# A change to a kernel

A Trainium2 kernel in Tile. Each change is traced through the code before it is run; then its result is given, and at the end why.

## The inputs

From the reference program:

~~~python
kernel_name = 'mk_pixart_seq_d1_seqx_r2_87c654'
~~~

The reference program's inputs, by name, type and shape:

~~~text
x: float32 [16, 224, 512]
cond_1024: float32 [16, 512]
ctx_1024: float32 [16, 750, 512]
L0_xcond_W_mod: float32 [512, 3072]
L0_xcond_b_mod: float32 [3072]
L0_xcond_W_qkv: float32 [512, 1536]
L0_xcond_b_qkv: float32 [1536]
L0_xcond_W_proj: float32 [512, 512]
L0_xcond_b_proj: float32 [512]
L0_xcond_W_qc: float32 [512, 512]
L0_xcond_b_qc: float32 [512]
L0_xcond_W_kvc: float32 [512, 1024]
L0_xcond_b_kvc: float32 [1024]
L0_xcond_W_cproj: float32 [512, 512]
L0_xcond_b_cproj: float32 [512]
L0_xcond_W_mlp1: float32 [512, 2048]
L0_xcond_b_mlp1: float32 [2048]
L0_xcond_W_mlp2: float32 [2048, 512]
L0_xcond_b_mlp2: float32 [512]
~~~

## The kernel

This version passes the check below. Parts that the changes do not touch are left out, as marked.

~~~python
from contextlib import ExitStack
import concourse.bass as bass
import concourse.tile as tile
from concourse import mybir
from concourse.masks import make_identity
from concourse._compat import with_exitstack
F32 = mybir.dt.float32
AF = mybir.ActivationFunctionType
ALU = mybir.AluOpType
AX = mybir.AxisListType
PSUM = bass.MemoryType.PSUM
EPS = 1e-6
# ... lines 13 to 36 left out
):
    nc = tc.nc
    B, N, H = x.shape
    S = context.shape[1]
    MLP = w_mlp1.shape[1]
    P = 128
    NH = 16
    HD = H // NH
    KC = H // P
    NF = MLP // P
    HG = P // HD
    TP = 112
    TC = N // TP
    CP = 125
    CC = S // CP
    CH = CC // 2
    PB = 2
    NP = B // PB
# ... lines 55 to 60 stand in the diff
    small = ctx.enter_context(tc.tile_pool(name="small", bufs=4))
    dram = ctx.enter_context(tc.tile_pool(name="dram", bufs=1, space=bass.MemoryType.DRAM))
    ident = const.tile([P, P], F32, name="ident")
    make_identity(nc, ident)
    eps = const.tile([P, 1], F32, name="eps")
    nc.gpsimd.memset(eps, EPS)
    neghalf = const.tile([P, 4], F32, name="neghalf")
    nc.gpsimd.memset(neghalf, -0.5)
    ones = const.tile([P, P], F32, name="ones")
    nc.gpsimd.memset(ones, 1.0)
    nms = []
    for i in range(3):
        t = const.tile([TP, TC, HG, HD], F32, name=f"nm{i}")
        nc.gpsimd.memset(t, 0.0)
        nms.append(t)
    o_mod, o_qkv = 0, 6 * KC
    o_qc = o_qkv + 3 * KC
    o_kvc = o_qc + KC
    o_mlp = o_kvc + 2 * KC
    nbias = o_mlp + NF
    brow = const.tile([nbias, P], F32, name="brow")
    for off, vec in ((o_mod, b_mod), (o_qkv, b_qkv), (o_qc, b_qc), (o_kvc, b_kvc), (o_mlp, b_mlp1)):
        rows = vec.shape[0] // P
        nc.scalar.dma_start(out=brow[off : off + rows, :], in_=vec.rearrange("(r p) -> r p", p=P))
    bcol = const.tile([P, nbias], F32, name="bcol")
    def bias_rows(pool, vec, rows, name):
        t = pool.tile([rows, vec.shape[0]], F32, name=name, bufs=1)
# ... lines 88 to 106 stand in the diff
        return tc.keep_in_program_order(nc.tensor.matmul(*args, **kw))
    def turn(*args):
        return tc.keep_in_program_order(nc.tensor.transpose(*args))
    class Norm:
        def __init__(self, outs, ins, rows):
            self.outs, self.ins, self.rows = outs, ins, rows
            self.mv = small.tile([P, 4, 2], F32, name="mv", bufs=6)
        def stats(self, i):
            r = self.rows
            st = small.tile([P, 6], F32, name="stats")
            nc.vector.bn_stats(st[:r], self.ins[i])
            nc.vector.bn_aggr(self.mv[:r, i, :], st[:r])
        def apply(self):
            r, n = self.rows, len(self.ins)
            rstd = small.tile([P, 4], F32, name="rstd")
            nb = small.tile([P, 4], F32, name="nb")
            nc.gpsimd.tensor_tensor(rstd[:r, :n], self.mv[:r, :n, 1], eps[:r].to_broadcast([r, n]), ALU.add)
            nc.gpsimd.tensor_tensor(rstd[:r, :n], rstd[:r, :n], neghalf[:r, :n], ALU.pow)
            for i in range(n):
                nc.gpsimd.tensor_scalar(
                    nb[:r, i : i + 1], self.mv[:r, i, 0:1], rstd[:r, i : i + 1], -1.0, ALU.mult, ALU.mult
                )
                nc.gpsimd.tensor_scalar(
                    self.outs[i], self.ins[i], rstd[:r, i : i + 1], nb[:r, i : i + 1], ALU.mult, ALU.add
                )
        def all(self):
# ... lines 133 to 215 stand in the diff
            ALU.mult, ALU.add,
        )
    def transpose_pair(pool, psum, xn, p, i_shift, i_scale, k):
        ps = psum.tile([P, 512], F32, name="mm")
        for t in range(PT):
            turn(ps[:, t * TP : (t + 1) * TP], xn[t // TC][:, t % TC, k * P : (k + 1) * P], ident[:TP, :TP])
        xt = pool.tile([P, PN], F32, name="xt", bufs=2 * KC)
        for j in range(PB):
            modulate(ps[:, j * N : (j + 1) * N], xt[:, j * N : (j + 1) * N], PB * p + j, k, i_shift, i_scale)
        return xt
    def max_rows(pool, psum, nm):
        ps = psum.tile([P, 512], F32, name="mm")
        for c in range(TC):
            turn(ps[:, c * TP : (c + 1) * TP], nm[:, c].rearrange("p s d -> p (s d)"), ident[:TP, :TP])
        row = pool.tile([P, N], F32, name="mrow", bufs=2)
        nc.vector.tensor_copy(row, ps[:, :N])
        return row
    def weights_t(pool, psum, row, q_ap, k_ap, chunks, rows, bufs):
        st = psum.tile([P, HG, 512], F32, name="sc")
# ... lines 235 to 242 left out
        for j, kc in enumerate(chunks):
# ... lines 244 to 248 left out
        pt = pool.tile([rows, HG, n * N], F32, name="pt", bufs=bufs)
        nc.scalar.activation(pt, st[:rows, :, : n * N], AF.Exp)
        return pt
    def values(o, pt, v_ap, chunks, rows, first, last):
        for j, kc in enumerate(chunks):
            for what in range(2):
                for s in range(HG):
                    lhs = v_ap(s, kc) if what == 0 else ones[:rows, :HD]
                    mm(
                        o[s * HD : (s + 1) * HD, what * N : (what + 1) * N], lhs,
                        pt[:, s, j * N : (j + 1) * N],
# ... lines 260 to 262 left out
    def normalize(pool, o, dst):
        rinv = pool.tile([P, N], F32, name="rinv", bufs=1)
        nc.vector.reciprocal(rinv, o[:, N : 2 * N])
        nc.vector.tensor_tensor(dst, o[:, :N], rinv, ALU.mult)
    def value_bias(pool, psum, w, vec, o_v, name):
        t = bias_rows(pool, vec, TP, name)
        ps = psum.tile([P, 512], F32, name="mm")
        for g in range(KC):
            rep = small.tile([P, TP], F32, name="rep", bufs=2)
            nc.vector.tensor_copy(rep, bcol[:, o_v + g : o_v + g + 1].to_broadcast([P, TP]))
            mm(ps[:TP, :H], rep, w[:, g, :], start=(g == 0), stop=(g == KC - 1))
        nc.vector.tensor_tensor(t, ps[:TP, :H], t, ALU.add)
        return t
# ... lines 276 to 292 stand in the diff
        xts = {}
        xns = {}
        norms = {}
        gate = {}
        def project_qk(p, m):
# ... lines 298 to 304 stand in the diff
            bm = bcol[:, o_qkv + m : o_qkv + m + 1]
            if m < KC:
                nc.vector.tensor_scalar(t, ps[:, :PN], bm, SCALE, ALU.add, ALU.mult)
            else:
                nc.scalar.activation(t, ps[:, :PN], AF.Identity, bias=bm)
            qk[p, m] = t
        def project_v(p, c):
# ... lines 312 to 318 stand in the diff
            nc.scalar.copy(t, ps[:TP, :H])
            vs[p, c] = t
        def fetch(p):
            for b in range(PB * p, PB * (p + 1)):
                xs[b] = load_x(sa, tokens(x, b), 6)
        def norm_begin(p):
            for b in range(PB * p, PB * (p + 1)):
                xns[b] = sa.tile([TP, TC, H], F32, name="xn", bufs=PB)
                norms[b] = Norm(
                    [xns[b][:, c, :] for c in range(TC)], [xs[b][:, c, :] for c in range(TC)], TP
                )
        def turn_x(p, k):
            xts.setdefault(p, []).append(
                transpose_pair(
                    sa, ps_mm, [xns[PB * p + j] for j in range(PB)], p, i_shift_a, i_scale_a, k
                )
            )
# ... lines 336 to 343 stand in the diff
        def at_slot(p, u, slot, f):
            if p < NP:
                plan.setdefault((p, u, slot), []).append(f)
# ... lines 347 to 356 stand in the diff
                    at_slot(p, 0, 0, lambda n=n: fetch(n))
                at_slot(p, 1, 0, lambda n=n: norm_begin(n))
                for t in range(PT):
                    at_slot(
                        p, 1 + t // 2, t % 2, lambda n=n, t=t: norms[PB * n + t // TC].stats(t % TC)
                    )
                for j in range(PB):
                    at_slot(p, 1 + j, 1, lambda n=n, j=j: norms[PB * n + j].apply())
                for k in range(KC):
                    at_slot(p, 4 + k // 3, 1 - k // 3, lambda n=n, k=k: turn_x(n, k))
                for t in range(PT):
                    at_slot(p, 5 + t // 2, t % 2, lambda n=n, t=t: project_v(n, t))
                at_slot(p, 7, 0, lambda n=n: project_qk(n, 0))
                at_slot(p, 7, 1, lambda n=n: project_qk(n, KC))
        def self_scores(p, g, j, nm):
            sc = ps_s.tile([P, HG, 512], F32, name="sc")
            for c in range(TC):
                for s in range(HG):
                    r = slice(s * HD, (s + 1) * HD)
                    lo = j * N + c * TP
# ... lines 377 to 385 left out
        def self_weights(p, g, j, row):
            return weights_t(
                sa, ps_s, row,
                lambda s: qk[p, g][s * HD : (s + 1) * HD, j * N : (j + 1) * N],
                lambda s, kc: qk[p, KC + g][
                    s * HD : (s + 1) * HD, j * N + kc * TP : j * N + (kc + 1) * TP
                ],
                range(TC), TP, 2,
            )
        def self_values(p, g, j, pt):
            o = ps_o.tile([P, 512], F32, name="o")
            values(
                o, pt, lambda s, kc: vs[p, j * TC + kc][:, (g * HG + s) * HD : (g * HG + s + 1) * HD],
                range(TC), TP, True, True,
            )
            if g == 0 and j == 0:
                at[p] = []
# ... lines 403 to 412 stand in the diff
        project_qk(0, KC)
        for t in range(PT):
            project_v(0, t)
        bproj = value_bias(sa, ps_mm, wproj, b_proj, o_qkv + 2 * KC, "bproj")
        units = [(p, g, j) for p in range(NP) for g in range(KC) for j in range(PB)]
        was = None
        for i, (p, g, j) in enumerate(units):
            u = g * PB + j
            nm = nms[i % 3]
            self_scores(p, g, j, nm)
            run(plan, (p, u, 0))
            if was:
                pt = self_weights(*was, row)
            row = max_rows(sa, ps_mm, nm)
            run(plan, (p, u, 1))
# ... lines 428 to 447 stand in the diff
        kt = {}
# ... lines 449 to 464 stand in the diff
            lo = (c % CH) * CP
# ... lines 466 to 482 stand in the diff
            if c == 0:
                vt[b] = ca.tile([CP, CC, H], F32, name="vt", bufs=2)
            ps = ps_mm.tile([P, 512], F32, name="mm")
# ... lines 486 to 492 stand in the diff
        def fetch(b):
            xs[b] = load_x(ca, x_self[b], 4)
        def norm_begin(b):
            xns[b] = ca.tile([TP, TC, H], F32, name="xn", bufs=1)
            norms[b] = Norm(
                [xns[b][:, c, :] for c in range(TC)], [xs[b][:, c, :] for c in range(TC)], TP
            )
        def turn_x(b, k):
            if k == 0:
                xt[b] = ca.tile([P, KC, N], F32, name="xt", bufs=2)
            ps = ps_mm.tile([P, 512], F32, name="mm")
            for i in range(2):
                for c in range(TC):
                    lo = i * N + c * TP
                    turn(ps[:, lo : lo + TP], xns[b][:, c, (k + i) * P : (k + i + 1) * P], ident[:TP, :TP])
            nc.scalar.copy(xt[b][:, k : k + 2, :], ps[:, : 2 * N].rearrange("p (k t) -> p k t", k=2))
        def project_q(b, m):
            ps = ps_mm.tile([P, 512], F32, name="mm")
            for k in range(KC):
                mm(
                    ps[:, :N], wqc[:, k, m * P : (m + 1) * P], xt[b][:, k, :],
                    start=(k == 0), stop=(k == KC - 1),
                )
# ... lines 516 to 575 stand in the diff
            values(
                o, pt, lambda s, kc: vt[b][:, kc, (g * HG + s) * HD : (g * HG + s + 1) * HD],
                (2 * n, 2 * n + 1), CP, n == 0, n == CH - 1,
            )
        class Late:
            def __init__(self, b, g, row):
                self.u, self.row, self.pts = (b, g), row, {}
            def weights(self, n):
                self.pts[n] = cross_weights_t(*self.u, n, self.row)
            def values(self, n):
                if n == 0:
                    self.o = ps_o.tile([P, 512], F32, name="o")
                cross_values(*self.u, n, self.o, self.pts.pop(n))
                if n == CH - 1:
                    b, g = self.u
# ... lines 591 to 616 stand in the diff
        late = None
        for i, (b, g) in enumerate(units):
            part = small.tile([TP, TC, HG, 2], F32, name="part")
            cross_max(b, g, 0, 0, part)
            run(plan, (b, g, 0))
            if late:
                late.weights(0)
# ... lines 624 to 626 left out
            if late:
                late.weights(1)
                late.values(0)
            cross_max(b, g, 1, 0, part)
            run(plan, (b, g, 3))
            if late:
                late.weights(2)
                late.values(1)
            cross_max(b, g, 1, 1, part)
# ... lines 636 to 712 stand in the diff
    "L0_xcond_W_proj", "L0_xcond_b_proj", "L0_xcond_W_qc", "L0_xcond_b_qc",
    "L0_xcond_W_kvc", "L0_xcond_b_kvc", "L0_xcond_W_cproj", "L0_xcond_b_cproj",
    "L0_xcond_W_mlp1", "L0_xcond_b_mlp1", "L0_xcond_W_mlp2", "L0_xcond_b_mlp2",
]
_OUTS = [((16, 224, 512), "float32")]
def kernel(**inputs):
# ... lines 719 to 725 left out
    for name in _INS:
        a = _np.ascontiguousarray(inputs[name])
        arrays[f"in_{name}_dram"] = a
        args.append(nc.dram_tensor(f"in_{name}_dram", a.shape, _mybir.dt.from_np(a.dtype), kind="ExternalInput").ap())
    for i, (shape, dtype) in enumerate(_OUTS):
        dt = _mybir.dt.from_np(_np.dtype(dtype))
        args.append(nc.dram_tensor(f"out_{i}_dram", shape, dt, kind="ExternalOutput").ap())
# ... lines 733 to 737 left out
~~~

## The check

Each version is built for the chip and then run in the instruction-level simulator with its race detector on. The run must end, and the outputs must be finite and agree with the reference within bounds. A version can fail by a data race, a semaphore race, a deadlock, NaN or inf, wrong values, a read of memory that it has not written, or a refusal by the build. The simulator fills memory that was never written with NaN and refuses most reads of bytes that still belong to an earlier tile. Tile gives a tile its slot at its first write; tiles of one tag take their slots in the order in which the code first writes them, while other ready work may be reordered; a deadlock over slots is found when the kernel is built.

## Change 1, to the kernel above

~~~diff
--- before.py
+++ after.py
@@ -55,6 +55,11 @@
     PT = PB * TC
     HS = CH * CP
     PN = PB * N
+    GB = 4
+    NG = B // GB
+    GT = GB * N
+    GC = GT // P
+    HT = GT // 2
     SCALE = float(HD) ** -0.5
     assert N == TC * TP and S == CC * CP and PN <= 512 and TC * N <= 512
     const = ctx.enter_context(tc.tile_pool(name="const", bufs=1))
@@ -88,19 +93,19 @@
         nc.scalar.dma_start(out=t, in_=vec.partition_broadcast(rows))
         return t
     mod_t = const.tile([P, 4 * KC, B], F32, name="mod_t")
-    gates = const.tile([B, 2, H], F32, name="gates")
     i_shift_a, i_scale_a, i_shift_m, i_scale_m = 0, KC, 2 * KC, 3 * KC
     x_self = [dram.tile([TP, TC, H], F32, name=f"x_self{b}") for b in range(B)]
-    x_cross = [dram.tile([TP, TC, H], F32, name=f"x_cross{b}") for b in range(B)]
+    x_cross = [dram.tile([GT, H], F32, name=f"x_cross{q}") for q in range(NG)]
+    gate_d = [dram.tile([B, H], F32, name=f"gate_d{i}") for i in range(2)]
     def load_x(pool, src, bufs):
         t = pool.tile([TP, TC, H], F32, name="x", bufs=bufs)
         nc.sync.dma_start(out=t, in_=src)
         return t
     def tokens(dram_x, b):
         return dram_x[b].rearrange("(c p) d -> p c d", p=TP)
-    def load_w(pool, w, name):
+    def load_w(pool, w, name, bufs=1):
         kc = w.shape[0] // P
-        t = pool.tile([P, kc, w.shape[1]], F32, name=name, bufs=1)
+        t = pool.tile([P, kc, w.shape[1]], F32, name=name, bufs=bufs)
         nc.sync.dma_start(out=t, in_=w.rearrange("(k p) n -> p k n", p=P))
         return t
     def mm(*args, **kw):
@@ -133,83 +138,88 @@
             for i in range(len(self.ins)):
                 self.stats(i)
             self.apply()
-    def gate_rows(pool, psum, which, b):
-        sel = small.tile([B, TP], F32, name="sel", bufs=2)
-        nc.vector.tensor_copy(sel, ident[:B, b : b + 1].to_broadcast([B, TP]))
-        ps = psum.tile([P, 512], F32, name="mm")
-        mm(ps[:TP, :H], sel, gates[:, which, :], start=True, stop=True)
-        g = pool.tile([TP, H], F32, name="gate", bufs=2)
-        nc.scalar.copy(g, ps[:TP, :H])
+    def gate_rows(pool, which, lo, n):
+        g = pool.tile([n, H], F32, name="gate", bufs=3)
+        at = lo
+        while at < lo + n:
+            b = at // N
+            to = min((b + 1) * N, lo + n)
+            nc.sync.dma_start(out=g[at - lo : to - lo, :], in_=gate_d[which][b].partition_broadcast(to - at))
+            at = to
         return g
     def add_to_x(pool, ps, x_ap, bias, gate):
-        t = pool.tile([TP, H], F32, name="upd", bufs=2)
+        r = ps.shape[0]
+        t = pool.tile([r, H], F32, name="upd", bufs=2)
         nc.vector.tensor_tensor(t, ps, bias, ALU.add)
         if gate is not None:
             nc.gpsimd.tensor_tensor(t, t, gate, ALU.mult)
         nc.gpsimd.tensor_tensor(x_ap, x_ap, t, ALU.add)
-    def project_heads(psum, a_t, w, lo):
-        ps = psum.tile([P, 512], F32, name="mm")
+    def project_heads(ps, a_t, w, lo):
         for g in range(KC):
             mm(ps[:TP, :H], a_t[g][:, lo : lo + TP], w[:, g, :], start=(g == 0), stop=(g == KC - 1))
         return ps[:TP, :H]
-    cross_weights = ExitStack()
     self_pools = ExitStack()
     ws = self_pools.enter_context(tc.tile_pool(name="w_self", bufs=1))
     sa = self_pools.enter_context(tc.tile_pool(name="sa", bufs=3))
+    mod_pool = ExitStack()
+    mp = mod_pool.enter_context(tc.tile_pool(name="mod", bufs=2, side="right"))
+    attention_psum = ExitStack()
+    ps_s = attention_psum.enter_context(tc.tile_pool(name="at_s", bufs=1, space=PSUM))
+    ps_mm = attention_psum.enter_context(tc.tile_pool(name="at_mm", bufs=3, space=PSUM))
+    ps_o = attention_psum.enter_context(tc.tile_pool(name="at_o", bufs=1, space=PSUM))
     xs = {}
-    with tc.tile_pool(name="mod", bufs=2, side="right") as mp, tc.tile_pool(name="mod_ps", bufs=2, space=PSUM) as mps:
-        c_in = mp.tile([B, H], F32, name="c_in", bufs=1)
-        nc.scalar.dma_start(out=c_in, in_=cond)
-        bg = mp.tile([B, 2, H], F32, name="bg", bufs=1)
-        for i in range(2):
-            lo = (2 + 3 * i) * H
-            nc.scalar.dma_start(out=bg[:, i, :], in_=b_mod[lo : lo + H].partition_broadcast(B))
-        w_part = []
-        for i in range(6):
-            wt = mp.tile([P, KC, H], F32, name="w_mod", bufs=5)
-            nc.sync.dma_start(
-                out=wt, in_=w_mod[:, i * H : (i + 1) * H].rearrange("(k p) n -> p k n", p=P)
-            )
-            w_part.append(wt)
-            if i == 2:
-                for b in range(PB):
-                    xs[b] = load_x(sa, tokens(x, b), 6)
-        c_act = mp.tile([B, H], F32, name="c_act", bufs=1)
-        nc.scalar.activation(c_act, c_in, AF.Silu)
-        ps = mps.tile([P, 512], F32, name="tr")
-        nc.tensor.transpose(ps[:, :nbias], brow, ident[:nbias, :nbias])
-        nc.vector.tensor_copy(bcol, ps[:, :nbias])
-        for i in (1, 4):
-            sl = bcol[:, o_mod + i * KC : o_mod + (i + 1) * KC]
-            nc.vector.tensor_scalar(sl, sl, 1.0, None, ALU.add)
-        c_t = mp.tile([P, KC, B], F32, name="c_t", bufs=1)
-        ps = mps.tile([P, 512], F32, name="tr")
-        for k in range(KC):
-            nc.tensor.transpose(ps[:, k * B : (k + 1) * B], c_act[:, k * P : (k + 1) * P], ident[:B, :B])
-        nc.vector.tensor_copy(c_t.rearrange("p k b -> p (k b)"), ps[:, : KC * B])
-        for i in range(6):
-            ps = mps.tile([P, 512], F32, name="mod_mm")
-            if i % 3 == 2:
+    w_part = {}
+    def load_part(i):
+        w_part[i] = load_w(mp, w_mod[:, i * H : (i + 1) * H], "w_mod", 2)
+    c_in = mp.tile([B, H], F32, name="c_in", bufs=1)
+    nc.scalar.dma_start(out=c_in, in_=cond)
+    load_part(0)
+    for b in range(PB):
+        xs[b] = load_x(sa, tokens(x, b), 6)
+    load_part(1)
+    wq, wk, wv = (load_w(ws, w_qkv[:, i * H : (i + 1) * H], f"wqkv{i}") for i in range(3))
+    load_part(2)
+    load_part(3)
+    wproj = load_w(ws, w_proj, "wproj")
+    bg = mp.tile([B, 2, H], F32, name="bg", bufs=1)
+    for i in range(2):
+        lo = (2 + 3 * i) * H
+        nc.scalar.dma_start(out=bg[:, i, :], in_=b_mod[lo : lo + H].partition_broadcast(B))
+    c_act = mp.tile([B, H], F32, name="c_act", bufs=1)
+    nc.scalar.activation(c_act, c_in, AF.Silu)
+    c_t = mp.tile([P, KC, B], F32, name="c_t", bufs=1)
+    ps = ps_mm.tile([P, 512], F32, name="mm")
+    for k in range(KC):
+        turn(ps[:, k * B : (k + 1) * B], c_act[:, k * P : (k + 1) * P], ident[:B, :B])
+    nc.vector.tensor_copy(c_t.rearrange("p k b -> p (k b)"), ps[:, : KC * B])
+    ps = ps_mm.tile([P, 512], F32, name="mm")
+    turn(ps[:, :nbias], brow, ident[:nbias, :nbias])
+    nc.vector.tensor_copy(bcol, ps[:, :nbias])
+    for i in (1, 4):
+        sl = bcol[:, o_mod + i * KC : o_mod + (i + 1) * KC]
+        nc.vector.tensor_scalar(sl, sl, 1.0, None, ALU.add)
+    def make_part(i):
+        w = w_part[i]
+        ps = ps_mm.tile([P, 512], F32, name="mm")
+        if i % 3 == 2:
+            for k in range(KC):
+                mm(ps[:B, :H], c_t[:, k, :], w[:, k, :], start=(k == 0), stop=(k == KC - 1))
+            g = mp.tile([B, H], F32, name="gates", bufs=1)
+            nc.vector.tensor_tensor(g, ps[:B, :H], bg[:, i // 3, :], ALU.add)
+            nc.sync.dma_start(out=gate_d[i // 3], in_=g)
+        else:
+            slot = (i // 3) * 2 + i % 3
+            for m in range(KC):
                 for k in range(KC):
-                    nc.tensor.matmul(
-                        ps[:B, :H], c_t[:, k, :], w_part[i][:, k, :], start=(k == 0), stop=(k == KC - 1)
+                    mm(
+                        ps[:, m * B : (m + 1) * B], w[:, k, m * P : (m + 1) * P], c_t[:, k, :],
+                        start=(k == 0), stop=(k == KC - 1),
                     )
-                nc.vector.tensor_tensor(gates[:, i // 3, :], ps[:B, :H], bg[:, i // 3, :], ALU.add)
-            else:
-                slot = (i // 3) * 2 + i % 3
-                for m in range(KC):
-                    for k in range(KC):
-                        nc.tensor.matmul(
-                            ps[:, m * B : (m + 1) * B],
-                            w_part[i][:, k, m * P : (m + 1) * P],
-                            c_t[:, k, :],
-                            start=(k == 0), stop=(k == KC - 1),
-                        )
-                for m in range(KC):
-                    nc.vector.tensor_scalar(
-                        mod_t[:, slot * KC + m, :], ps[:, m * B : (m + 1) * B],
-                        bcol[:, o_mod + i * KC + m : o_mod + i * KC + m + 1], None, ALU.add,
-                    )
+            for m in range(KC):
+                nc.vector.tensor_scalar(
+                    mod_t[:, slot * KC + m, :], ps[:, m * B : (m + 1) * B],
+                    bcol[:, o_mod + i * KC + m : o_mod + i * KC + m + 1], None, ALU.add,
+                )
     def modulate(psum_ap, dst, b, k, i_shift, i_scale):
         nc.vector.tensor_scalar(
             dst, psum_ap, mod_t[:, i_scale + k, b : b + 1], mod_t[:, i_shift + k, b : b + 1],
@@ -276,17 +286,28 @@
     def run(plan, key):
         for f in plan.pop(key, ()):
             f()
-    with (
-        tc.tile_pool(name="sa_s", bufs=1, space=PSUM) as ps_s,
-        tc.tile_pool(name="sa_mm", bufs=3, space=PSUM) as ps_mm,
-        tc.tile_pool(name="sa_o", bufs=1, space=PSUM) as ps_o,
-    ):
-        wc_pool = cross_weights.enter_context(tc.tile_pool(name="w_cross", bufs=1, side="right"))
-        wqkv = load_w(ws, w_qkv, "wqkv")
-        wproj = load_w(ws, w_proj, "wproj")
-        wqc = load_w(wc_pool, w_qc, "wqc")
-        wkvc = load_w(wc_pool, w_kvc, "wkvc")
-        wcproj = load_w(wc_pool, w_cproj, "wcproj")
+    cx = {}
+    cnorms = {}
+    def load_ctx(b, hf):
+        for c in range(hf * CH, (hf + 1) * CH):
+            t = cw["cx"].tile([CP, H], F32, name="cx")
+            nc.sync.dma_start(out=t, in_=context[b, c * CP : (c + 1) * CP, :])
+            cx[b, c] = t
+        ts = [cx[b, c] for c in range(hf * CH, (hf + 1) * CH)]
+        cnorms[b, hf] = Norm(ts, ts, CP)
+    cross_weights = ExitStack()
+    context_pools = ExitStack()
+    cw = {}
+    def load_cross():
+        mod_pool.close()
+        p = cross_weights.enter_context(tc.tile_pool(name="w_cross", bufs=1, side="right"))
+        cw["qc"] = load_w(p, w_qc, "wqc")
+        cw["proj"] = load_w(p, w_cproj, "wcproj")
+        cw["mx"] = cross_weights.enter_context(tc.tile_pool(name="mx", bufs=4, side="right"))
+        p = context_pools.enter_context(tc.tile_pool(name="w_kv", bufs=1, side="right"))
+        cw["k"], cw["v"] = (load_w(p, w_kvc[:, i * H : (i + 1) * H], f"wkvc{i}") for i in range(2))
+        cw["cx"] = context_pools.enter_context(tc.tile_pool(name="cx", bufs=2 * CH, side="right"))
+    if True:
         qk = {}
         vs = {}
         at = {}
@@ -298,7 +319,7 @@
             ps = ps_mm.tile([P, 512], F32, name="mm")
             for k in range(KC):
                 mm(
-                    ps[:, :PN], wqkv[:, k, m * P : (m + 1) * P], xts[p][k],
+                    ps[:, :PN], (wq, wk)[m // KC][:, k, (m % KC) * P : (m % KC + 1) * P], xts[p][k],
                     start=(k == 0), stop=(k == KC - 1),
                 )
             t = sa.tile([P, PN], F32, name="qk", bufs=6)
@@ -312,7 +333,7 @@
             ps = ps_mm.tile([P, 512], F32, name="mm")
             for k in range(KC):
                 mm(
-                    ps[:TP, :H], xts[p][k][:, c * TP : (c + 1) * TP], wqkv[:, k, 2 * H : 3 * H],
+                    ps[:TP, :H], xts[p][k][:, c * TP : (c + 1) * TP], wv[:, k, :],
                     start=(k == 0), stop=(k == KC - 1),
                 )
             t = sa.tile([TP, H], F32, name="v", bufs=2 * PT)
@@ -336,8 +357,8 @@
         def project(p, t):
             b, c = PB * p + t // TC, t % TC
             if c == 0:
-                gate[b] = gate_rows(sa, ps_mm, 0, b)
-            add_to_x(sa, project_heads(ps_mm, at[p], wproj, t * TP), xs[b][:, c, :], bproj, gate[b])
+                gate[b] = gate_rows(sa, 0, b * N, TP)
+            add_to_x(sa, project_heads(ps_mm.tile([P, 512], F32, name="mm"), at[p], wproj, t * TP), xs[b][:, c, :], bproj, gate[b])
             if c == TC - 1:
                 nc.sync.dma_start(out=x_self[b], in_=xs[b])
         plan = {}
@@ -347,10 +368,21 @@
         for p in range(NP):
             for g in range(1, KC):
                 at_slot(p, 2 * g - 2, 0, lambda p=p, g=g: project_qk(p, g))
-                at_slot(p, 2 * g - 2, 1, lambda p=p, g=g: project_qk(p, KC + g))
+                at_slot(
+                    p, 2 * g - 2 + (p == NP - 1), 1 - (p == NP - 1), lambda p=p, g=g: project_qk(p, KC + g)
+                )
             if p:
                 for t in range(PT):
-                    at_slot(p, 1 + t // 2 * 2, t % 2, lambda p=p, t=t: project(p - 1, t))
+                    u, slot = (1 + t // 2 * 2, t % 2) if p < NP - 1 else ((3, 1), (5, 1), (6, 0), (7, 0))[t]
+                    at_slot(p, u, slot, lambda p=p, t=t: project(p - 1, t))
+            else:
+                at_slot(p, 1, 0, lambda: make_part(2))
+                at_slot(p, 1, 1, lambda: make_part(3))
+                at_slot(p, 1, 1, lambda: load_part(4))
+                at_slot(p, 1, 1, lambda: load_part(5))
+                at_slot(p, 3, 0, lambda: make_part(4))
+                at_slot(p, 3, 1, lambda: make_part(5))
+                at_slot(p, 3, 1, load_cross)
             n = p + 1
             if n < NP:
                 if n > 1:
@@ -403,10 +435,12 @@
             if j == 0:
                 at[p].append(sa.tile([P, PN], F32, name="at", bufs=KC + 2))
             normalize(sa, o, at[p][g][:, j * N : (j + 1) * N])
-        fetch(1)
         norm_begin(0)
         for j in range(PB):
             norms[j].all()
+        make_part(0)
+        make_part(1)
+        fetch(1)
         for k in range(KC):
             turn_x(0, k)
         project_qk(0, 0)
@@ -428,20 +462,59 @@
             if was:
                 self_values(*was, pt)
             was = (p, g, j)
+            if i == len(units) - 4:
+                for hf in range(2):
+                    load_ctx(0, hf)
+                    cnorms[0, hf].all()
         self_values(*was, self_weights(*was, row))
         for t in range(PT):
             project(NP - 1, t)
         assert not plan
     self_pools.close()
-    with (
-        tc.tile_pool(name="ca", bufs=2) as ca,
-        tc.tile_pool(name="ca_s", bufs=1, space=PSUM) as ps_s,
-        tc.tile_pool(name="ca_mm", bufs=3, space=PSUM) as ps_mm,
-        tc.tile_pool(name="ca_o", bufs=1, space=PSUM) as ps_o,
-    ):
+    mlp_in = ExitStack()
+    mlp = {}
+    mx = {}
+    def mlp_begin():
+        context_pools.close()
+        p = mlp_in.enter_context(tc.tile_pool(name="ml_in", bufs=1, side="right", reuse_waits="tile"))
+        mlp["in"] = p
+        mlp["w1"] = [load_w(p, w_mlp1[:, i * H : (i + 1) * H], f"w1_{i}") for i in range(MLP // H)]
+    def mlp_load(i):
+        q, c = divmod(i, GC)
+        mx[i] = cw["mx"].tile([P, H], F32, name="mx")
+        nc.sync.dma_start(out=mx[i], in_=x_cross[q][c * P : (c + 1) * P, :])
+    def mlp_norm(i):
+        Norm([mx[i]], [mx[i]], P).all()
+    def mlp_turn(psum, i):
+        q, c = divmod(i, GC)
+        if c == 0:
+            mlp["xt"] = [mlp["in"].tile([P, GT], F32, name=f"mxt{k}") for k in range(KC)]
+        xn = mx.pop(i)
+        ps = psum.tile([P, 512], F32, name="mm")
+        for k in range(KC):
+            turn(ps[:, k * P : (k + 1) * P], xn[:, k * P : (k + 1) * P], ident)
+        lo, hi = c * P, (c + 1) * P
+        while lo < hi:
+            b = lo // N
+            to = min((b + 1) * N, hi)
+            for k in range(KC):
+                at = (k - c) * P
+                modulate(
+                    ps[:, at + lo : at + to], mlp["xt"][k][:, lo:to], q * GB + b, k, i_shift_m, i_scale_m
+                )
+            lo = to
+    def mlp_1(ps, m, half):
+        w, lo = mlp["w1"][m // KC], (m % KC) * P
+        for k in range(KC):
+            mm(
+                ps[:, :HT], w[:, k, lo : lo + P], mlp["xt"][k][:, half * HT : (half + 1) * HT],
+                start=(k == 0), stop=(k == KC - 1),
+            )
+    wqc, wcproj, wkc, wvc = cw["qc"], cw["proj"], cw["k"], cw["v"]
+    cxt_pool = context_pools.enter_context(tc.tile_pool(name="cxt", bufs=4, side="right", reuse_waits="tile"))
+    with tc.tile_pool(name="ca", bufs=2, reuse_waits="tile") as ca:
         xs = {}
         xns = {}
-        cx = {}
         cxt = {}
         xt = {}
         qt = {}
@@ -449,16 +522,9 @@
         vt = {}
         at = {}
         norms = {}
-        def load_ctx(b, hf):
-            for c in range(hf * CH, (hf + 1) * CH):
-                t = ca.tile([CP, H], F32, name="cx", bufs=2 * CH)
-                nc.sync.dma_start(out=t, in_=context[b, c * CP : (c + 1) * CP, :])
-                cx[b, c] = t
-            ts = [cx[b, c] for c in range(hf * CH, (hf + 1) * CH)]
-            norms[b, hf] = Norm(ts, ts, CP)
         def turn_ctx(b, c):
             if c % CH == 0:
-                cxt[b, c // CH] = ca.tile([P, KC, HS], F32, name="cxt", bufs=2)
+                cxt[b, c // CH] = cxt_pool.tile([P, KC, HS], F32, name="cxt")
             ps = ps_mm.tile([P, 512], F32, name="mm")
             for k in range(KC):
                 turn(ps[:, k * CP : (k + 1) * CP], cx[b, c][:, k * P : (k + 1) * P], ident[:CP, :CP])
@@ -466,17 +532,17 @@
             nc.scalar.copy(
                 cxt[b, c // CH][:, :, lo : lo + CP], ps[:, : KC * CP].rearrange("p (k t) -> p k t", k=KC)
             )
-        def project_k(b, hf, m):
-            if hf == 0 and m == 0:
-                kt[b] = ca.tile([P, KC, S], F32, name="kt", bufs=2)
+        def project_k(b, m, hf):
+            if hf == 0:
+                kt[b, m] = ca.tile([P, S], F32, name="kt", bufs=3)
             ps = ps_mm.tile([P, 512], F32, name="mm")
             for k in range(KC):
                 mm(
-                    ps[:, :HS], wkvc[:, k, m * P : (m + 1) * P], cxt[b, hf][:, k, :],
+                    ps[:, :HS], wkc[:, k, m * P : (m + 1) * P], cxt[b, hf][:, k, :],
                     start=(k == 0), stop=(k == KC - 1),
                 )
             nc.scalar.activation(
-                kt[b][:, m, hf * HS : (hf + 1) * HS], ps[:, :HS], AF.Identity,
+                kt[b, m][:, hf * HS : (hf + 1) * HS], ps[:, :HS], AF.Identity,
                 bias=bcol[:, o_kvc + m : o_kvc + m + 1],
             )
         def project_v(b, c):
@@ -486,7 +552,7 @@
             lo = (c % CH) * CP
             for k in range(KC):
                 mm(
-                    ps[:CP, :H], cxt[b, c // CH][:, k, lo : lo + CP], wkvc[:, k, H : 2 * H],
+                    ps[:CP, :H], cxt[b, c // CH][:, k, lo : lo + CP], wvc[:, k, :],
                     start=(k == 0), stop=(k == KC - 1),
                 )
             nc.scalar.copy(vt[b][:, c, :], ps[:CP, :H])
@@ -516,60 +582,76 @@
             t = ca.tile([P, N], F32, name="qt", bufs=3)
             nc.vector.tensor_scalar(t, ps[:, :N], bcol[:, o_qc + m : o_qc + m + 1], SCALE, ALU.add, ALU.mult)
             qt[b, m] = t
-        def project(b, c):
-            add_to_x(ca, project_heads(ps_mm, at[b], wcproj, c * TP), xs[b][:, c, :], bcproj, None)
+        def project(b, c, ps=None):
+            if ps is None:
+                ps = ps_mm.tile([P, 512], F32, name="mm")
+            add_to_x(ca, project_heads(ps, at[b], wcproj, c * TP), xs[b][:, c, :], bcproj, None)
             if c == TC - 1:
-                nc.sync.dma_start(out=x_cross[b], in_=xs[b])
+                lo = b % GB * N
+                nc.sync.dma_start(
+                    out=x_cross[b // GB][lo : lo + N, :].rearrange("(c p) d -> p c d", p=TP), in_=xs[b]
+                )
         plan = {}
         def at_slot(b, g, slot, f):
             plan.setdefault((b, g, slot), []).append(f)
         for b in range(B):
-            for g in range(1, KC):
-                at_slot(b, g - 1, (0, 4, 4)[g - 1], lambda b=b, g=g: project_q(b, g))
+            n = b + 1
+            for g in range(KC):
+                f, m = (b, g + 1) if g < KC - 1 else (n, 0)
+                if f < B:
+                    for hf in range(2):
+                        at_slot(b, g, 2 * hf, lambda f=f, m=m, hf=hf: project_k(f, m, hf))
+                    at_slot(b, g, 4, lambda f=f, m=m: project_q(f, m))
             if b:
                 at_slot(b, 1, 3, lambda b=b: project(b - 1, 0))
-                at_slot(b, 2, 0, lambda b=b: project(b - 1, 1))
-            n = b + 1
+                at_slot(b, 2, 4, lambda b=b: project(b - 1, 1))
+            else:
+                for c in range(CC):
+                    at_slot(0, 0, c // 2 + 1, lambda c=c: project_v(0, c))
             if n < B:
                 for c in range(CH):
-                    at_slot(b, 0, 0, lambda n=n, c=c: turn_ctx(n, c))
-                    at_slot(b, 1, 2, lambda n=n, c=c: turn_ctx(n, CH + c))
-                for m in range(KC):
-                    at_slot(b, 0, 1 + m, lambda n=n, m=m: project_k(n, 0, m))
-                    at_slot(b, 2 + m // 3, (1 + m) % 4 if m < 3 else 0, lambda n=n, m=m: project_k(n, 1, m))
-                for c in range(CH):
-                    at_slot(b, 1, c, lambda n=n, c=c: project_v(n, c))
-                    at_slot(b, 3, 1 + c, lambda n=n, c=c: project_v(n, CH + c))
-                at_slot(b, 1, 0, lambda n=n: fetch(n))
+                    at_slot(b, 0, 1, lambda n=n, c=c: turn_ctx(n, c))
+                    at_slot(b, 1, 4, lambda n=n, c=c: turn_ctx(n, CH + c))
+                for c, (u, slot) in enumerate(((0, 3), (1, 1), (2, 1), (2, 3), (3, 1), (3, 3))):
+                    at_slot(b, u, slot, lambda n=n, c=c: project_v(n, c))
+                at_slot(b, 0, 4, lambda n=n: fetch(n))
                 at_slot(b, 1, 3, lambda n=n: norm_begin(n))
                 at_slot(b, 1, 3, lambda n=n: norms[n].stats(0))
                 at_slot(b, 1, 4, lambda n=n: norms[n].stats(1))
                 at_slot(b, 1, 4, lambda n=n: norms[n].apply())
                 for k in range(0, KC, 2):
-                    at_slot(b, 3, 2, lambda n=n, k=k: turn_x(n, k))
-                at_slot(b, 3, 4, lambda n=n: project_q(n, 0))
+                    at_slot(b, 3, k, lambda n=n, k=k: turn_x(n, k))
+            if n == B:
+                for c in range(4):
+                    at_slot(b, 1, c, lambda c=c: mlp_load(c))
+                    at_slot(b, 2, c, lambda c=c: mlp_norm(c))
+                at_slot(b, 2, 4, mlp_begin)
+                for c in range(GC - 1):
+                    slot = (0, 0, 1, 2, 3, 4)[c]
+                    at_slot(b, 3, slot, lambda c=c: mlp_turn(ps_mm, c))
+                    if 4 + c < GC:
+                        at_slot(b, 3, slot, lambda c=c: mlp_load(4 + c))
+                        at_slot(b, 3, slot + 1, lambda c=c: mlp_norm(4 + c))
             if b + 2 < B:
-                at_slot(b, 0, 1, lambda b=b: load_ctx(b + 2, 0))
-                at_slot(b, 1, 3, lambda b=b: load_ctx(b + 2, 1))
-                for c in range(CH):
-                    at_slot(b, 2, c, lambda b=b, c=c: norms[b + 2, 0].stats(c))
-                    at_slot(b, 3, c, lambda b=b, c=c: norms[b + 2, 1].stats(c))
-                at_slot(b, 2, 3, lambda b=b: norms[b + 2, 0].apply())
-                at_slot(b, 3, 3, lambda b=b: norms[b + 2, 1].apply())
+                for hf in range(2):
+                    at_slot(b, (0, 1)[hf], (2, 4)[hf], lambda b=b, hf=hf: load_ctx(b + 2, hf))
+                    for c in range(CH):
+                        at_slot(b, 2 + hf, c, lambda b=b, hf=hf, c=c: cnorms[b + 2, hf].stats(c))
+                    at_slot(b, 2 + hf, 3, lambda b=b, hf=hf: cnorms[b + 2, hf].apply())
         def cross_max(b, g, c, hf, part):
             sc = ps_s.tile([P, HG, 512], F32, name="sc")
             for s in range(HG):
                 r = slice(s * HD, (s + 1) * HD)
                 mm(
                     sc[:TP, s, :HS], qt[b, g][r, c * TP : (c + 1) * TP],
-                    kt[b][r, g, hf * HS : (hf + 1) * HS], start=True, stop=True,
+                    kt[b, g][r, hf * HS : (hf + 1) * HS], start=True, stop=True,
                 )
             nc.vector.tensor_reduce(part[:, c, :, hf], sc[:TP, :, :HS], AX.X, ALU.max, negate=True)
         def cross_weights_t(b, g, n, row):
             return weights_t(
                 ca, ps_s, row,
                 lambda s: qt[b, g][s * HD : (s + 1) * HD, :],
-                lambda s, kc: kt[b][s * HD : (s + 1) * HD, g, kc * CP : (kc + 1) * CP],
+                lambda s, kc: kt[b, g][s * HD : (s + 1) * HD, kc * CP : (kc + 1) * CP],
                 (2 * n, 2 * n + 1), CP, 3,
             )
         def cross_values(b, g, n, o, pt):
@@ -591,26 +673,18 @@
                     t = ca.tile([P, N], F32, name="at", bufs=KC + 2)
                     normalize(ca, self.o, t)
                     at.setdefault(b, []).append(t)
-        load_ctx(0, 0)
-        load_ctx(0, 1)
         fetch(0)
         norm_begin(0)
+        norms[0].all()
         for hf in range(2):
-            norms[0, hf].all()
-            if hf == 0:
-                norms[0].all()
             for c in range(hf * CH, (hf + 1) * CH):
                 turn_ctx(0, c)
-            if B > 1:
-                load_ctx(1, hf)
-            for m in range(KC):
-                project_k(0, hf, m)
-            for c in range(hf * CH, (hf + 1) * CH):
-                project_v(0, c)
+            load_ctx(1, hf)
+            project_k(0, 0, hf)
         for k in range(0, KC, 2):
             turn_x(0, k)
         for hf in range(2):
-            norms[1, hf].all()
+            cnorms[1, hf].all()
         project_q(0, 0)
         bcproj = value_bias(ca, ps_mm, wcproj, b_cproj, o_kvc + KC, "bcproj")
         units = [(b, g) for b in range(B) for g in range(KC)]
@@ -636,77 +710,82 @@
             nm = nms[i % 3]
             nc.vector.tensor_reduce(nm[:, :, :, 0], part, AX.X, ALU.min)
             run(plan, (b, g, 4))
-            row = max_rows(ca, ps_mm, nm)
             if late:
                 late.values(2)
-            late = Late(b, g, row)
+            late = Late(b, g, max_rows(ca, ps_mm, nm))
+        early = {}
         for n in range(CH):
             late.weights(n)
+            if n == 0:
+                mlp_turn(ps_mm, GC - 1)
+            early[n, 0] = ps_mm.tile([P, 512], F32, name="mm")
+            mlp_1(early[n, 0], n, 0)
             late.values(n)
+        sc = ps_s.tile([P, HG, 512], F32, name="sc")
+        for m in range(2):
+            early[m, 1] = sc[:, TC + m, :]
+            mlp_1(early[m, 1], m, 1)
         for c in range(TC):
-            project(B - 1, c)
+            project(B - 1, c, sc[:, c, :])
         assert not plan
-    cross_weights.close()
-    with (
-        tc.tile_pool(name="w_mlp", bufs=1) as wm,
-        tc.tile_pool(name="ml", bufs=2) as ml,
-        tc.tile_pool(name="ml_h", bufs=3, space=PSUM) as ps_h,
-        tc.tile_pool(name="ml_mm", bufs=4, space=PSUM) as ps_mm,
-    ):
-        w1 = []
-        for i in range(MLP // H):
-            t = wm.tile([P, KC, H], F32, name=f"w1_{i}")
-            nc.sync.dma_start(
-                out=t, in_=w_mlp1[:, i * H : (i + 1) * H].rearrange("(k p) n -> p k n", p=P)
-            )
-            w1.append(t)
-        w2 = []
-        for i in range(MLP // H):
-            t = wm.tile([P, KC, H], F32, name=f"w2_{i}")
-            nc.sync.dma_start(
-                out=t, in_=w_mlp2[i * H : (i + 1) * H, :].rearrange("(k p) n -> p k n", p=P)
-            )
-            w2.append(t)
-        bmlp2 = bias_rows(ml, b_mlp2, TP, "bmlp2")
-        xs = {}
-        def mlp_in(p):
-            xns = []
-            for b in range(PB * p, PB * (p + 1)):
-                xs[b] = load_x(ml, x_cross[b], 2 * PB)
-                xn = ml.tile([TP, TC, H], F32, name="xn", bufs=PB)
-                Norm([xn[:, c, :] for c in range(TC)], [xs[b][:, c, :] for c in range(TC)], TP).all()
-                xns.append(xn)
-            return [transpose_pair(ml, ps_mm, xns, p, i_shift_m, i_scale_m, k) for k in range(KC)]
-        xt = mlp_in(0)
-        for p in range(NP):
-            hs = []
-            for m in range(NF):
-                ps = ps_h.tile([P, PN], F32, name="h_ps")
-                w, lo = w1[m // KC], (m % KC) * P
-                for k in range(KC):
-                    mm(
-                        ps, w[:, k, lo : lo + P], xt[k], start=(k == 0), stop=(k == KC - 1)
-                    )
-                t = ml.tile([P, PN], F32, name="h", bufs=NF + 4)
-                nc.scalar.activation(
-                    t, ps, AF.Gelu_apprx_tanh, bias=bcol[:, o_mlp + m : o_mlp + m + 1]
-                )
-                hs.append(t)
-            if p + 1 < NP:
-                xt = mlp_in(p + 1)
-            for j in range(PB):
-                b = PB * p + j
-                gate = gate_rows(ml, ps_mm, 1, b)
-                for c in range(TC):
+    with tc.tile_pool(name="ml", bufs=3, reuse_waits="tile") as ml:
+        hs = {}
+        def gelu(ps, m, half):
+            if half == 0:
+                hs[m] = ml.tile([P, GT], F32, name="h", bufs=NF + 1)
+            nc.scalar.activation(
+                hs[m][:, half * HT : (half + 1) * HT], ps[:, :HT], AF.Gelu_apprx_tanh,
+                bias=bcol[:, o_mlp + m : o_mlp + m + 1],
+            )
+        for (m, half), ps in early.items():
+            gelu(ps, m, half)
+        attention_psum.close()
+        w2 = [load_w(ml, w_mlp2[i * H : (i + 1) * H, :], f"w2_{i}") for i in range(MLP // H)]
+        bmlp2 = bias_rows(ml, b_mlp2, P, "bmlp2")
+        resid = {}
+        def fetch(i):
+            if i < NG * GC:
+                q, c = divmod(i, GC)
+                t = ml.tile([P, H], F32, name="xr")
+                nc.sync.dma_start(out=t, in_=x_cross[q][c * P : (c + 1) * P, :])
+                resid[i] = t, gate_rows(ml, 1, i * P, P)
+        fetch(0)
+        fetch(1)
+        with (
+            tc.tile_pool(name="ml_h", bufs=4, space=PSUM, reuse_waits="tile") as ps_h,
+            tc.tile_pool(name="ml_mm", bufs=4, space=PSUM, reuse_waits="tile") as ps_mm,
+        ):
+            for q in range(NG):
+                for m in range(NF):
+                    for half in range(2):
+                        if q or (m, half) not in early:
+                            ps = ps_h.tile([P, 512], F32, name="h_ps")
+                            mlp_1(ps, m, half)
+                            gelu(ps, m, half)
+                more = q + 1 < NG
+                if more:
+                    mlp_load((q + 1) * GC)
+                    mlp_load((q + 1) * GC + 1)
+                for c in range(GC):
+                    i = q * GC + c
+                    if more:
+                        if c + 2 < GC:
+                            mlp_load(i + GC + 2)
+                        mlp_norm(i + GC)
                     ps = ps_mm.tile([P, 512], F32, name="mm")
-                    lo = j * N + c * TP
                     for m in range(NF):
                         mm(
-                            ps[:TP, :H], hs[m][:, lo : lo + TP], w2[m // KC][:, m % KC, :],
+                            ps[:, :H], hs[m][:, c * P : (c + 1) * P], w2[m // KC][:, m % KC, :],
                             start=(m == 0), stop=(m == NF - 1),
                         )
-                    add_to_x(ml, ps[:TP, :H], xs[b][:, c, :], bmlp2, gate)
-                nc.sync.dma_start(out=out[b].rearrange("(c p) d -> p c d", p=TP), in_=xs[b])
+                    fetch(i + 2)
+                    if more:
+                        mlp_turn(ps_mm, i + GC)
+                    x_r, gate = resid.pop(i)
+                    add_to_x(ml, ps[:, :H], x_r, bmlp2, gate)
+                    nc.sync.dma_start(out=out.flatten_outer_dims()[i * P : (i + 1) * P, :], in_=x_r)
+    mlp_in.close()
+    cross_weights.close()
 _INS = [
     "x", "cond_1024", "ctx_1024",
     "L0_xcond_W_mod", "L0_xcond_b_mod", "L0_xcond_W_qkv", "L0_xcond_b_qkv",
~~~

### Trace

1. Hunks in order.
   - Constants: GB=4, NG=4, GT=896, GC=7, HT=448 (B=16, N=224, H=512). KC=4, HD=32, TP=112, TC=2, PT=4, PN=448, NP=8.
   - `x_cross` becomes four [896, 512] DRAM tiles; gates move to DRAM `gate_d`; `load_w` takes `bufs`.
   - `gate_rows` becomes broadcast DMAs; `project_heads` takes its PSUM tile.
   - Attention PSUM pools are shared by both phases: `sc` 4 banks, `mm` 3, `o` 1.
   - Modulation parts become `load_part`/`make_part`, with tag `w_mod` at 2 slots.
   - `load_cross` opens right-side pools mid-phase; `wqkv` is split into `wq`, `wk`, `wv`.
   - Self plan: in the last pair, K projections and `project(p - 1, t)` move; `make_part` is planned in pair 0.
   - Cross phase: `kt` per head group with 3 slots, `cxt` with 4, a new plan, and MLP prologue work in batch 15.
   - MLP: 896-token groups, `early` PSUM tiles, `h` at 17 slots, `mx` at 4, new residual loads.

2. PSUM budget. `sc` is [128, 4, 512] fp32, or 8 KiB and 4 banks, plus 3 plus 1: 8 banks. `attention_psum.close()` precedes `ml_h` (4) and `ml_mm` (4), again 8. The Trainium skill's PSUM page gives 8 banks per partition, so it fits exactly.

3. `w_mod` with 2 slots: can parts 2 and 3 lock up? Part 2 needs part 0 released by `make_part(0)`, which needs `c_t`, `bcol` and part 0. All their loads come earlier or go through the scalar queue. Parts 4 and 5 are loaded at (0,1,1), after `make_part(2)` and `make_part(3)` in list order. `load_cross` is appended after `make_part(5)`, so `mod_pool.close()` follows the last reader. This closes.

4. First readers of `mod_t`. `make_part(0)` and `make_part(1)` write slots 0 and 1 before `turn_x(0, k)`. Parts 3 and 4 write slots 2 and 3 in pair 0, long before `mlp_turn`. `gate_d[0]` is written at (0,1,0), and its first reader is `project(0, 0)` at (1,1,0). Every byte has a writer first.

5. Self plan, K projection of the last pair: `2 * g - 2 + 1`, slot 0, is u=1, 3, 5 for g=1, 2, 3. Group g is scored at u=2g, so it is ready in time. The six `qk` slots hold Q and K of g-2, g-1 and g at most. This closes.

6. Self plan, `project(p - 1, t)` of the last pair: `((3, 1), (5, 1), (6, 0), (7, 0))[t]`. Other pairs use (1,0), (1,1), (3,0), (3,1). Each call reads all four tiles, `a_t[g][:, lo : lo + TP]` for g=0..3, so none of the previous pair's `at` tiles is released until t=3 has run. The question is whether the `at` tag lasts until then.
   - The tag is `sa.tile([P, PN], F32, name="at", bufs=KC + 2)`, which is 6 slots.
   - In iteration u, `self_values(*was, pt)` handles unit u-1; a new tile appears when j=0, at u=1, 3, 5, 7 for g=0, 1, 2, 3.
   - Middle pair, p=3: entering u=1, `at[2]` holds 4. u=1 gives 5, u=3 gives 6. `project(2, 3)` runs at (3,1), before `self_values` of u=3, and frees four. At u=5 there is space.
   - Last pair, p=7: `at[6]` holds 4. u=1 writes `at[7][0]` (5). u=3 writes `at[7][1]` (6). At u=5 `at[7][2]` is the seventh live tile. By then t=0 and t=1 have been issued; t=2 stands at (6,0) and t=3 at (7,0). `at[7][0]` and `at[7][1]` are themselves read only by `project(NP - 1, t)` after the loop.
   So at u=5 no slot is free before `project(6, 3)` at (7,0).

7. Does the wait merely delay the vector write, or block what it waits for? In u=5, `normalize(sa, o, ...)` runs `nc.vector.tensor_tensor(dst, o[:, :N], rinv, ALU.mult)`. That is the first write of `at[7][2]`, so it stays blocked, and it also reads `o`. `o` comes from `ps_o`, opened with `bufs=1`.
   - In u=6, `self_values` for (7,2,1) takes the next `o` tile. Its matmuls cannot write until the blocked `tensor_tensor` has read the former `o`.
   - Those matmuls go through `mm`, which returns `tc.keep_in_program_order(nc.tensor.matmul(*args, **kw))`.
   - `project(6, 3)` at (7,0) also issues through `mm`, later in that order than u=6's values.
   The cycle is: `at[7][2]` write, waits `project(6, 3)` matmuls, wait on program order behind u=6's value matmuls, wait on `o`, waits `at[7][2]` write.

8. Could reordering break it? Vector and scalar work may be reordered, but the two PE pieces are pinned, and first writes of tag `at` follow code order, so no other tile gives way. A slot of pair 5 is no help: those were released in pair 6. Moving t=2 to (6,0), before u=6's values, does not help either, since t=3 still reads all four tiles. The chain stands on every schedule.

9. Remaining places, briefly. `kt` with 3 slots holds g-1 (late weights), g and g+1: enough. `cxt` with 4 slots holds two batches; batch b's last reader is `project_k(b, 3, 1)` at (b,2,2), before the reuse at (b+1,0,1). `mlp_begin` at (15,2,4) follows it, so closing `context_pools` is safe.

10. `vt` with 2 slots: `project_v(n, 0)` at (b,0,3) needs `vt[b-1]`, whose last reader is `late.values(2)` after slot 4. The copy holds one `mm` bank, and slot 4 takes one more of three, so the value matmuls still proceed. The same kind of question ends differently here, because the blocked write holds one of three `mm` banks, not the only bank of its pool.

11. MLP tail: `early` holds three `mm` banks and `sc[:, 2:4]`, while `project(15, c)` takes `sc[:, 0]` and `sc[:, 1]`; once the third is taken, nothing there requests another `mm` tile before `gelu`. `h` with 17 slots: group 1's second tile waits for group 0's output matmuls, which are earlier on PE. `mxt` with one slot is rewritten only after all of the group's first-layer matmuls.

12. Weighing. The cross and MLP rewrites show no open fault. The delayed projection in the last pair needs seven `at` tiles from six slots, with the releasing matmuls pinned behind matmuls that need the single `o` bank. That is certain on every schedule and would be met while the build allocates slots. The forecast is a deadlock over slots.

Verdict before the run: it deadlocks (chance of passing: 4 in 100).

### Result

The version deadlocked.

~~~text
DeadlockException: Deadlock detected!
Tile rep_5298 (needed by I-5299, InstTensorCopy from kernel.py::282) is waiting for a slot of tag 'rep' (without tag= or offset=, a tile's tag is its name) of pool 'small' (bufs=2); all of that tag's slots are held by rep_5292, rep_5295.
Tile cx_5185 (needed by I-5186, InstDMACopy from kernel.py::294) is waiting for a slot of tag 'cx' (without tag= or offset=, a tile's tag is its name) of pool 'cx' (bufs=6); all of that tag's slots are held by cx_4821, cx_4823, cx_4825, cx_4847, cx_4849, cx_4851.
Tile at_4937 (needed by I-4940, InstTensorTensor from kernel.py::276) is waiting for a slot of tag 'at' (without tag= or offset=, a tile's tag is its name) of pool 'sa' (bufs=6); all of that tag's slots are held by at_4079, at_4229, at_4390, at_4519, at_4634, at_4760.
Tile o_4982 (needed by I-4983, InstMatmult from kernel.py::112) is waiting for a slot of tag 'o' (without tag= or offset=, a tile's tag is its name) of pool 'at_o' (bufs=1); all of that tag's slots are held by o_4920.
If the tiles on a line above must be live at the same time, raise bufs= for their tag or give some of them another tag.
  line 812, in kernel: with _tile.TileContext(nc) as tc:
~~~

## Trying a fix

Steps 6 and 7 found this: `at_4937` is the seventh live `at` tile of six slots, `at_4079` to `at_4760` hold them all, and `o_4982` waits for `o_4920`. The release by `project(6, 3)` must come by (5,1), before iteration 5's value matmuls and normalization.

~~~diff
--- before.py
+++ after.py
@@ -374,5 +374,5 @@
             if p:
                 for t in range(PT):
-                    u, slot = (1 + t // 2 * 2, t % 2) if p < NP - 1 else ((3, 1), (5, 1), (6, 0), (7, 0))[t]
+                    u, slot = (1 + t // 2 * 2, t % 2) if p < NP - 1 else ((3, 1), (4, 1), (5, 0), (5, 1))[t]
                     at_slot(p, u, slot, lambda p=p, t=t: project(p - 1, t))
             else:
~~~

All four projections of pair 6 now precede iteration 5's `self_values` in program order, so its four `at` tiles can be released before `at[7][2]` needs a slot, with no extra SBUF. K projection and one output projection share (5,0), but each evacuates its own `mm` bank. The `rep` and `cx` waits look like followers of the blocked PE order. The main risk is a later fault in the rewritten cross or MLP phase that the deadlock hid. Chance of passing: 80 in 100.

The patched version passed the check.

The pass shows that all four waits of the message are gone, `rep` and `cx` included; it was not run on a chip. The patch cures the fault, but moves t=1 to t=3 ahead, so iterations 6 and 7 no longer hold an output projection of pair 6. The sentence before the patch that the release "must come by (5,1)" is false: at (6,0) after t=2, or at (6,1), `project(6, 3)` would still precede iteration 6's value matmuls, which are the first to need the held `o` bank. This follows from the code's order; no run tried it. The move of t=1 is not shown to be needed. No run tested the rewritten phases alone.

## Why change 1 failed

With the matmuls pinned in program order, postponed readers need slots for every tile of the tag that is live until they run, or a place in the matmul order ahead of work that needs the blocked write's bank. The slot half comes from the check's text, the order half from `tc.keep_in_program_order` in `mm`. In the passing kernel the projections of the pair before ended at `(3, 1)` in every pair, so its four tiles were free before a seventh was written.

On a chip. The build stops while the instructions are being ordered, so no program exists and nothing reaches a chip.

The trace in hindsight. Steps 6 to 8 decided it, and they hold: the count, the single `o` bank and the pinned matmul order. Step 10 left the two `vt` slots resting on scalar work proceeding around the blocked copy; the patched version keeps that code and passes, so it does not deadlock there. Step 11's tail stands unchanged as well; its 17 slots are `NF + 1`. The low forecast was right for the reason given.

To carry over. When a change postpones the readers of a tag's tiles, count the live tiles at each first write up to the last reader, and check whether the releasing matmuls are pinned behind work that needs the blocked write.
